# A change to a kernel

A Trainium2 kernel in Tile for eight cores. Each change is traced through the code before it is run; then its result is given, and at the end why.

## The inputs

From the reference program:

~~~python
kernel_name = 'mk_conv_preact_d2_conv_nchw256_d11418'
~~~

The reference program's inputs, by name, type and shape, before any split over the cores:

~~~text
x: bfloat16 [16, 256, 128, 128]
L0_conv_w1: bfloat16 [256, 256]
L0_conv_b1: bfloat16 [256]
L0_conv_w2: bfloat16 [256, 256]
L0_conv_b2: bfloat16 [256]
L1_conv_attn_w1: bfloat16 [64, 256]
L1_conv_attn_w2: bfloat16 [256, 64]
L1_conv_refine_w: bfloat16 [256, 1, 3, 3]
L1_conv_refine_b: bfloat16 [256]
~~~

## The kernel

This version passes the check below. Parts that the changes do not touch are left out, as marked.

~~~python
import numpy as np
import concourse.bass as bass
from concourse import mybir
from concourse.libnrt import get_dma_mask_from_physical, ArmIdentity
F32 = mybir.dt.float32
BF16 = mybir.dt.bfloat16
ACT = mybir.ActivationFunctionType
OP = mybir.AluOpType
ENG = mybir.EngineType
NB = 16
NLAND = 3
EPS = 1e-5
def input_shard_spec():
    return {}
def _arms(n=128):
    return {int(ArmIdentity(k, n=n).logical): ArmIdentity(k, n=n).pa for k in range(n)}
class Plan:
    HOP = 0.15
    def __init__(self, slots):
        self.tasks, self.slots = [], slots
    def add(self, name, eng, dur, fn, deps=(), prio=0, take=None, give=None):
        t = dict(name=name, eng=eng, dur=dur, fn=fn, prio=prio, take=take, give=give, n=len(self.tasks))
        t["deps"] = [d if isinstance(d, tuple) else (d, 0.0) for d in deps if d is not None]
        self.tasks.append(t)
        return t
    def order(self):
        free = {}
        slots = {k: [0.0] * n for k, n in self.slots.items()}
        users = {}
        for t in self.tasks:
            if t["give"] is not None:
                users[t["give"]["n"]] = users.get(t["give"]["n"], 0) + 1
        waiting = {t["n"]: len(t["deps"]) for t in self.tasks}
        after = {}
# ... lines 35 to 39 left out
        while ready:
# ... lines 41 to 56 left out
            t["start"], t["end"] = at, at + t["dur"]
            free[t["eng"]] = t["end"]
            if t["take"]:
                s = slots[t["take"]]
                s.remove(min(s))
            if t["give"] is not None:
                n = t["give"]["n"]
                users[n] -= 1
                last[n] = max(last.get(n, 0.0), t["end"])
                if not users[n]:
                    slots[t["give"]["take"]].append(last[n])
            out.append(t)
            for w in after.get(t["n"], ()):
# ... lines 70 to 72 left out
        assert len(out) == len(self.tasks), [t["name"] for t in self.tasks if "end" not in t][:8]
        out.sort(key=lambda t: (t["start"], t["n"]))
        return out
def kernel(tc, ins, outs):
    nc = tc.nc
    x, out = ins["x"], outs[0]
    xv = x.rearrange("b (h p) r w -> b p h r w", p=128)
    ov = out.rearrange(
        "b (h i c) (k j r) w -> b h j c k i (r w)", h=2, i=4, c=32, k=8, j=4, r=4
    )
    pid = nc.sync.partition_id()
    P = 128
    pidx = np.arange(P)
    table = np.concatenate(
        [
            (pidx[:, None] // 8 == pidx[None, :] // 8) / 8.0,
            (pidx[:, None] % 32 == pidx[None, :] % 32) / 64.0,
            (pidx[:, None] % 32 == pidx[None, :] % 32) * 1.0,
            (pidx[:, None] // 8 == pidx[None, :] // 8) / (8.0 * 16384),
            np.eye(P),
            (pidx[:, None] % 32 == np.arange(32)[None, :]) * 1.0,
            (pidx[:, None] // 32 == np.arange(4)[None, :]) * 1.0,
        ],
        axis=1,
# ... lines 97 to 111 left out
    ):
        nc.scalar.preload_act_table_set("natural_log_exp_and_others")
        kt = cp.tile([P, table.shape[1]], F32, name="kt")
        et = cp.tile([P, 4], F32, name="et")
        w1n = cp.tile([P, 2, 256], BF16, name="w1n")
        w2n = cp.tile([P, 2, 256], BF16, name="w2n")
        a1n = cp.tile([64, 256], BF16, name="a1n")
        a2n = cp.tile([P, 2, 64], BF16, name="a2n")
        bb = cp.tile([P, 2, 2], BF16, name="bb")
        rw = cp.tile([P, 2, 9], BF16, name="rw")
        xt = {}
        def load(b):
            t = xp.tile([P, 2, 18, 128], BF16, name="xt")
            xt[b] = t
            nc.sync.dma_start(out=t[:, :, 1:17, :], in_=xv[b, :, :, bass.ds(pid * 16, 16), :])
            nc.sync.dma_start(out=t[:, :, 0:1, :], in_=xv[b, :, :, bass.ds((pid * 16 + 127) % 128, 1), :])
            nc.sync.dma_start(out=t[:, :, 17:18, :], in_=xv[b, :, :, bass.ds((pid * 16 + 16) % 128, 1), :])
# ... lines 129 to 140 left out
        idb = cp.tile([P, P], BF16, name="idb")
        d32 = cp.tile([P, 32], BF16, name="d32")
        nc.vector.tensor_copy(idb[:], I128)
        nc.vector.tensor_copy(d32[:], D32)
        w1T = cp.tile([P, 2, 256], BF16, name="w1T")
        w2T = cp.tile([P, 2, 256], BF16, name="w2T")
        a1T = cp.tile([P, 2, 64], F32, name="a1T")
        a2T = cp.tile([64, 2, 128], F32, name="a2T")
        for wn, wT in ((w1n, w1T), (w2n, w2T)):
            for kh in range(2):
                ps = pp.tile([P, 512], F32, name="sm")
# ... lines 152 to 160 left out
        ps = pp.tile([P, 512], F32, name="sm")
        for kh in range(2):
            nc.tensor.matmul(ps[:, kh * 64 : kh * 64 + 64], lhsT=a1n[:, kh * 128 : kh * 128 + 128], rhs=idb[0:64, 0:64], start=True, stop=True)
        nc.vector.tensor_copy(a1T[:].rearrange("p a b -> p (a b)"), ps[:, 0:128])
        ps = pp.tile([P, 512], F32, name="sm")
        for oh in range(2):
            nc.tensor.matmul(ps[0:64, oh * 128 : oh * 128 + 128], lhsT=a2n[:, oh, :], rhs=idb[:], start=True, stop=True)
        nc.vector.tensor_copy(a2T[:].rearrange("p a b -> p (a b)"), ps[0:64, 0:256])
        wd = cp.tile([P, 2, 9, 32], BF16, name="wd")
        rwf = cp.tile([P, 2, 9], F32, name="rwf")
        nc.vector.tensor_copy(rwf[:], rw[:])
        for h in range(2):
            for t in range(9):
                nc.vector.tensor_scalar(wd[:, h, t, :], d32[:], rwf[:, h, t : t + 1], None, op0=OP.mult)
        bf = cp.tile([P, 2, 2], F32, name="bf")
        nc.vector.tensor_copy(bf[:], bb[:])
        zeros = cp.tile([P, 36], F32, name="zeros")
        nc.vector.memset(zeros[:], 0.0)
        FS = [6, 8, 8, 64]
        exch = [[cp.tile([P, 8, FS[s]], F32, name=f"ex{s}_{q}") for q in range(2)] for s in range(4)]
        own = [[cp.tile([P, FS[s]], F32, name=f"own{s}_{q}") for q in range(2)] for s in range(4)]
        for q in range(2):
            nc.vector.memset(own[0][q][:], 1.0)
        land = [cp.tile([P, 8, 4, 512], BF16, name=f"land{q}") for q in range(NLAND)]
        crx = [cp.tile([P, 8, 1], F32, name=f"crx{q}") for q in range(NLAND)]
        cro = [cp.tile([P, 1], F32, name=f"cro{q}") for q in range(NLAND)]
        outs_shared = [e[:] for s in exch for e in s] + [t[:] for t in land] + [t[:] for t in crx]
        order = tc.manual_schedule(engines={ENG.PE, ENG.DVE, ENG.Activation, ENG.Pool, ENG.SP})
        with (
            tc.collective(replica_groups=[list(range(8))], shared_outs=outs_shared, sems=8 + 2 * NLAND) as cc,
            order,
        ):
            landsem = cc.sems[8 : 8 + NLAND]
            credsem = cc.sems[8 + NLAND :]
            V, G_, A_ = nc.vector, nc.gpsimd, nc.scalar
            plan = Plan({"mm": 3, "sm": 2})
            EXCH, XY = 5.0, mybir.AxisListType.XY
            S = {}
            T = {}
            def exchange(s, b):
                q = b % 2
                sem = cc.sems[2 * s + q]
                inc = cc.remote_dma_broadcast_einops(
                    exch[s][q][:], own[s][q][:], remote_sem=sem, repeat="R p f -> S p R f"
                )
                cc.wait_inc(sem, inc, acquire=[exch[s][q][:]])
            def small(b, name, w):
                S[name, b] = sp.tile([P] + list(w), F32, name=name)
                return S[name, b]
            def rsqrt(dst, src):
                A_.activation(dst, src, ACT.Ln)
                A_.activation(dst, dst, ACT.Exp, scale=-0.5)
            def psum(pool, key):
                if pool == "mm":
                    S[key] = mp.tile([P, 2, 512], F32, name="mm")
                else:
                    S[key] = pp.tile([P, 512], F32, name="sm")
                return S[key]
            def task(key, eng, dur, fn, deps=(), lag=0.0, **kw):
                b = key[1]
                def go():
                    with nc.named_scope(f"{key[0][0].upper()}{b}"):
                        fn()
                deps = [d if isinstance(d[-1], float) else (d, 0.0) for d in deps if d is not None]
                deps = [(T[d], lat) for d, lat in deps if d[1] >= 0]
                if "give" in kw:
                    kw["give"] = T[kw["give"]]
                T[key] = plan.add(key, eng, dur, go, deps, prio=b + lag, **kw)
            def stage_a(b):
                t = xt
                for h in range(2):
                    for n in range(4):
                        def f(h=h, n=n):
                            if (h, n) == (0, 0):
                                S["st", b] = sp.tile([P, 2, 4, 6], F32, name="st0")
                            V.bn_stats(S["st", b][:, h, n, :], xt[b][:, h, 1 + 4 * n : 5 + 4 * n, :].rearrange("p r w -> p (r w)"))
                        task(("a_bn", b, h, n), "DVE", 0.6, f, [(("ld", b), 6.0)])
                    def f(h=h):
                        V.bn_aggr(own[0][b % 2][:, 3 * h + 1 : 3 * h + 3], S["st", b][:, h].rearrange("p a b -> p (a b)"))
                    task(("a_ag", b, h), "DVE", 0.1, f, [(("a_bn", b, h, 3), 0.15), ("c_1", b - 2)])
                task(("a_x", b), "Pool", 0.1, lambda: exchange(0, b), [("a_ag", b, 0), ("a_ag", b, 1)])
            def fold_tasks(b, st, wT, scale, mean, bias, first, sc_task, prev_conv):
                def f_ml():
                    ml = S["ml" + st, b] = sp.tile([P, 2, 2], BF16, name="ml" + st)
                    G_.tensor_copy(ml[:, :, 0], mean())
                    G_.tensor_tensor(ml[:, :, 1], mean(), ml[:, :, 0], op=OP.subtract)
                task((st + "_ml", b), "Pool", 0.3, f_ml, [first])
                def f_ws():
                    ws = S["ws" + st, b] = sp.tile([P, 2, 256], BF16, name="ws" + st, bufs=1)
                    for kh in range(2):
                        V.tensor_scalar(ws[:, kh, :], wT[:, kh, :], scale()[:, kh : kh + 1], None, op0=OP.mult)
                task((st + "_ws", b), "DVE", 0.3, f_ws, [sc_task] + prev_conv, lag=-0.5)
                def f_bp():
                    ps = psum("sm", ("bp" + st, b))
                    ws, ml = S["ws" + st, b], S["ml" + st, b]
                    for oh in range(2):
                        for kh in range(2):
                            nc.tensor.matmul(
                                ps[:, 2 * oh : 2 * oh + 2],
                                lhsT=ws[:, kh, oh * 128 : oh * 128 + 128],
                                rhs=ml[:, kh, :],
                                start=(kh == 0),
                                stop=(kh == 1),
                            )
                task((st + "_bp", b), "PE", 0.25, f_bp, [(st + "_ws", b), (st + "_ml", b)], lag=-0.5, take="sm")
                def f_bs():
                    bs = small(b, "bs" + st, [2])
                    pv = S["bp" + st, b][:, 0:4].rearrange("p (o l) -> p o l", l=2)
                    V.tensor_tensor(bs[:], bias, pv[:, :, 0], op=OP.subtract)
                    V.tensor_tensor(bs[:], bs[:], pv[:, :, 1], op=OP.subtract)
                task((st + "_bs", b), "DVE", 0.2, f_bs, [(st + "_bp", b)], lag=-0.5, give=(st + "_bp", b))
            def conv_unit(b, st, src, oh, u):
                def f():
                    ps = psum("mm", ("mm" + st, b, oh, u))
                    ws = S["ws" + st, b]
                    for kh in range(2):
                        for q in range(2):
                            r0 = 1 + 8 * u + 4 * q
                            nc.tensor.matmul(
                                ps[:, q, :],
                                lhsT=ws[:, kh, oh * 128 : oh * 128 + 128],
                                rhs=src()[:, kh, r0 : r0 + 4, :],
                                start=(kh == 0),
                                stop=(kh == 1),
                            )
                return f
            def conv_halo(b, st, src, oh):
                def f():
                    ps = psum("sm", ("sm" + st, b, oh))
                    ws = S["ws" + st, b]
                    for kh in range(2):
                        nc.tensor.matmul(
                            ps[:, 0:256],
                            lhsT=ws[:, kh, oh * 128 : oh * 128 + 128],
                            rhs=src()[:, kh, 0:18:17, :],
                            start=(kh == 0),
                            stop=(kh == 1),
                        )
                return f
            def stage_b(b):
                def f1():
                    mv = S["mv", b] = sp.tile([P, 2, 2], F32, name="mv0", bufs=4)
                    for h in range(2):
                        V.bn_aggr(mv[:, h, :], exch[0][b % 2][:, :, 3 * h : 3 * h + 3])
                    mean, var = mv[:, :, 0], mv[:, :, 1]
                    e4 = small(b, "e40", [4])
                    V.tensor_copy(e4[:, 0:2], mean)
                    V.tensor_tensor(e4[:, 2:4], mean, mean, op=OP.mult)
                    V.tensor_tensor(e4[:, 2:4], e4[:, 2:4], var, op=OP.add)
                task(("b_1", b), "DVE", 0.7, f1, [(("a_x", b), EXCH)], lag=-0.5)
                def f2():
                    ps = psum("sm", ("bg", b))
                    nc.tensor.matmul(ps[:, 0:4], lhsT=G, rhs=S["e40", b][:], start=True, stop=True)
                task(("b_2", b), "PE", 0.1, f2, [("b_1", b)], lag=-0.5, take="sm")
                def f3():
                    g4 = small(b, "g40", [4])
                    V.tensor_copy(g4[:], S["bg", b][:, 0:4])
                    sq = small(b, "sq0", [2])
                    V.tensor_tensor(sq[:], g4[:, 0:2], g4[:, 0:2], op=OP.mult)
                    V.tensor_tensor(sq[:], g4[:, 2:4], sq[:], op=OP.subtract)
                    sc = small(b, "sc0", [2])
                    V.tensor_scalar(sc[:], sq[:], EPS, EPS * EPS, op0=OP.mult, op1=OP.add)
                    V.tensor_tensor(sc[:], sc[:], S["mv", b][:, :, 1], op=OP.add)
                task(("b_3", b), "DVE", 0.7, f3, [("b_2", b)], lag=-0.5, give=("b_2", b))
                task(("b_4", b), "ACT", 0.4, lambda: rsqrt(S["sc0", b][:], S["sc0", b][:]), [("b_3", b)], lag=-0.5)
                fold_tasks(
                    b, "b", w1T, lambda: S["sc0", b], lambda: S["mv", b][:, :, 0], bf[:, 0, :], ("b_1", b), ("b_4", b),
                    [("b_pe", b - 1, 1, 1), ("b_hp", b - 1, 1)],
                )
                for oh in range(2):
                    for u in range(2):
                        free = [("c_pe", b - 1, 1, 1), ("c_hp", b - 1, 1)]
                        task(("b_pe", b, oh, u), "PE", 1.06, conv_unit(b, "b", lambda: xt[b], oh, u), [("b_bp", b)] + free, take="mm")
                        def f(oh=oh, u=u):
                            if (oh, u) == (0, 0):
                                S["ht", b] = wp.tile([P, 2, 18, 128], BF16, name="ht")
                            n = 2 * oh + u
                            A_.activation(
                                S["ht", b][:, oh, 1 + 8 * u : 9 + 8 * u, :].rearrange("p r w -> p (r w)"),
                                S["mmb", b, oh, u][:].rearrange("p a b -> p (a b)"),
                                ACT.Relu,
                                bias=S["bsb", b][:, oh : oh + 1],
                                accum_out=own[1][b % 2][:, n : n + 1],
                            )
                        task(("b_ev", b, oh, u), "ACT", 1.12, f, [("b_pe", b, oh, u), ("b_bs", b)] + free, give=("b_pe", b, oh, u))
                        def f(oh=oh, u=u):
                            n = 2 * oh + u
                            d = S["ht", b][:, oh, 1 + 8 * u : 9 + 8 * u, :].rearrange("p r w -> p (r w)")
                            jk = wp.tile([P, 1024], BF16, name="junk")
                            V.scalar_tensor_tensor(
                                jk[:], d, 1.0, d, op0=OP.mult, op1=OP.mult, accum_out=own[1][b % 2][:, 4 + n : 5 + n]
                            )
                        task(("b_sq", b, oh, u), "DVE", 1.15, f, [("b_ev", b, oh, u), ("d_1", b - 2)])
                    task(("b_hp", b, oh), "PE", 0.28, conv_halo(b, "b", lambda: xt[b], oh), [("b_bp", b), ("c_hp", b - 1, 1), ("b_pe", b, oh, 1)], lag=0.1, take="sm")
                    def f(oh=oh):
                        pv = S["smb", b, oh][:, 0:256].rearrange("p (r w) -> p r w", r=2)
                        A_.activation(S["ht", b][:, oh, 0:18:17, :], pv, ACT.Relu, bias=S["bsb", b][:, oh : oh + 1])
                    task(("b_he", b, oh), "ACT", 0.37, f, [("b_hp", b, oh), ("b_bs", b), ("b_ev", b, 0, 0)], lag=0.1, give=("b_hp", b, oh))
                task(("b_x", b), "Pool", 0.1, lambda: exchange(1, b), [("b_sq", b, oh, u) for oh in range(2) for u in range(2)])
            def gather_sums(s, b, name):
                rd = small(b, name, [2, 2])
                v = exch[s][b % 2][:].rearrange("p k (s o u) -> p (s o) k u", s=2, u=2)
                V.tensor_reduce(rd[:].rearrange("p a b -> p (a b)"), v, axis=XY, op=OP.add)
                return rd
            def stage_c(b):
                def f1():
                    rd = gather_sums(1, b, "rd1")
                    mv = small(b, "mv1", [2, 2])
                    V.tensor_scalar(mv[:], rd[:], 1.0 / 16384, None, op0=OP.mult)
                    sc = small(b, "sc1", [2])
                    V.tensor_tensor(sc[:], mv[:, 0, :], mv[:, 0, :], op=OP.mult)
                    V.tensor_tensor(sc[:], mv[:, 1, :], sc[:], op=OP.subtract)
                    V.tensor_scalar(sc[:], sc[:], 0.0, EPS, op0=OP.max, op1=OP.add)
                task(("c_1", b), "DVE", 0.7, f1, [(("b_x", b), EXCH)], lag=-0.5)
                task(("c_2", b), "ACT", 0.4, lambda: rsqrt(S["sc1", b][:], S["sc1", b][:]), [("c_1", b)], lag=-0.5)
                fold_tasks(
                    b, "c", w2T, lambda: S["sc1", b], lambda: S["mv1", b][:, 0, :], bf[:, 1, :], ("c_1", b), ("c_2", b),
                    [("c_pe", b - 1, 1, 1), ("c_hp", b - 1, 1)],
                )
                for oh in range(2):
                    for u in range(2):
                        free = [("f_pe", b - 2, 1, 1)]
                        need = [("c_bp", b), ("b_ev", b, 1, 1)] + free
                        task(("c_pe", b, oh, u), "PE", 1.06, conv_unit(b, "c", lambda: S["ht", b], oh, u), need, take="mm")
                        def f(oh=oh, u=u):
                            if (oh, u) == (0, 0):
                                S["x1", b] = wp.tile([P, 2, 18, 132], BF16, name="x1", bufs=2)
                            n = 2 * oh + u
                            A_.activation(
                                S["x1", b][:, oh, 1 + 8 * u : 9 + 8 * u, 2:130],
                                S["mmc", b, oh, u][:].rearrange("p a (r w) -> p (a r) w", w=128),
                                ACT.Relu,
                                bias=S["bsc", b][:, oh : oh + 1],
                                accum_out=own[2][b % 2][:, n : n + 1],
                            )
                        task(("c_ev", b, oh, u), "ACT", 1.12, f, [("c_pe", b, oh, u), ("c_bs", b)] + free, give=("c_pe", b, oh, u))
                        on_pool = oh == 0
                        def f(oh=oh, u=u, eng=G_ if on_pool else V):
                            r = slice(1 + 8 * u, 9 + 8 * u)
                            d = S["x1", b][:, oh, r, 2:130]
                            eng.tensor_tensor(d, d, xt[b][:, oh, r, :], op=OP.add)
                        task(("c_ad", b, oh, u), "Pool" if on_pool else "DVE", 2.0 if on_pool else 0.6, f, [("c_ev", b, oh, u)])
                        on_act = oh == 0
                        def f(oh=oh, u=u, on_act=on_act):
                            n = 2 * oh + u
                            d = S["x1", b][:, oh, 1 + 8 * u : 9 + 8 * u, 2:130]
                            o = own[2][b % 2][:, 4 + n : 5 + n]
                            jk = wp.tile([P, 1024], BF16, name="junka" if on_act else "junk")
                            jv = jk[:].rearrange("p (r w) -> p r w", w=128)
                            if on_act:
                                A_.activation(jv, d, ACT.Square, accum_out=o)
                            else:
                                V.scalar_tensor_tensor(jv, d, 1.0, d, op0=OP.mult, op1=OP.mult, accum_out=o)
                        task(("c_sq", b, oh, u), "ACT" if on_act else "DVE", 1.15, f, [("c_ad", b, oh, u)])
                    task(("c_hp", b, oh), "PE", 0.28, conv_halo(b, "c", lambda: S["ht", b], oh), [("c_bp", b), ("b_he", b, 1), ("c_pe", b, oh, 1)], lag=0.1, take="sm")
                    def f(oh=oh):
                        pv = S["smc", b, oh][:, 0:256].rearrange("p (r w) -> p r w", r=2)
                        A_.activation(S["x1", b][:, oh, 0:18:17, 2:130], pv, ACT.Relu, bias=S["bsc", b][:, oh : oh + 1])
                    task(("c_he", b, oh), "ACT", 0.37, f, [("c_hp", b, oh), ("c_bs", b), ("c_ev", b, 0, 0)], lag=0.1, give=("c_hp", b, oh))
                    def f(oh=oh):
                        d = S["x1", b][:, oh, 0:18:17, 2:130]
                        V.tensor_tensor(d, d, xt[b][:, oh, 0:18:17, :], op=OP.add)
                    task(("c_ha", b, oh), "DVE", 0.2, f, [("c_he", b, oh)], lag=0.1)
                task(("c_x", b), "Pool", 0.1, lambda: exchange(2, b), [("c_sq", b, oh, u) for oh in range(2) for u in range(2)])
            def stage_d(b):
                def f1():
                    rd = gather_sums(2, b, "rd2")
                    V.scalar_tensor_tensor(rd[:, 0, :], S["mv", b][:, :, 0], 16384.0, rd[:, 0, :], op0=OP.mult, op1=OP.add)
                task(("d_1", b), "DVE", 0.3, f1, [(("c_x", b), EXCH)], lag=-0.5)
                def f2():
                    ps = psum("sm", ("dg", b))
                    nc.tensor.matmul(ps[:, 0:4], lhsT=GN, rhs=S["rd2", b][:].rearrange("p a b -> p (a b)"), start=True, stop=True)
                task(("d_2", b), "PE", 0.1, f2, [("d_1", b)], lag=-0.5, take="sm")
                task(("d_3", b), "DVE", 0.1, lambda: V.tensor_copy(small(b, "g42", [4])[:], S["dg", b][:, 0:4]), [("d_2", b)], lag=-0.5, give=("d_2", b))
                def f4():
                    g4, t = S["g42", b], S["x1", b]
                    mo = small(b, "mo", [2, 2])
                    G_.tensor_copy(
                        t[:, :, :, 1:131:129],
                        g4[:, 0:2].rearrange("p (h a b) -> p h a b", a=1, b=1).broadcast_to([P, 2, 18, 2]),
                    )
                    for h in range(2):
                        G_.tensor_scalar(mo[:, h, :], et[:, 2:4], g4[:, h : h + 1], None, op0=OP.mult)
                def f5(h, e):
                    row = S["x1", b][:, h, 17 * e, 2:130]
                    G_.tensor_scalar(row, row, et[:, e : e + 1], S["mo", b][:, h, e : e + 1], op0=OP.mult, op1=OP.add)
# ... lines 447 to 449 left out
                def f6():
                    g4 = S["g42", b]
                    rs = small(b, "rs", [2])
                    V.tensor_tensor(rs[:], g4[:, 0:2], g4[:, 0:2], op=OP.mult)
                    V.tensor_tensor(rs[:], g4[:, 2:4], rs[:], op=OP.subtract)
                    V.tensor_scalar(rs[:], rs[:], 0.0, EPS, op0=OP.max, op1=OP.add)
                task(("d_6", b), "DVE", 0.4, f6, [("d_3", b)])
                task(("d_7", b), "ACT", 0.4, lambda: rsqrt(S["rs", b][:], S["rs", b][:]), [("d_6", b)])
                def f8():
                    pm = small(b, "pm", [2])
                    V.scalar_tensor_tensor(pm[:], S["rd2", b][:, 0, :], 1.0 / 16384, S["g42", b][:, 0:2], op0=OP.mult, op1=OP.subtract)
                    V.tensor_tensor(pm[:], pm[:], S["rs", b][:], op=OP.mult)
                task(("d_8", b), "DVE", 0.3, f8, [("d_7", b)])
                def f9():
                    ps = psum("sm", ("da", b))
                    for kh in range(2):
                        nc.tensor.matmul(ps[0:64, 0:1], lhsT=a1T[:, kh, :], rhs=S["pm", b][:, kh : kh + 1], start=(kh == 0), stop=(kh == 1))
                task(("d_9", b), "PE", 0.15, f9, [("d_8", b)], take="sm")
                def f10():
                    hid = S["hid", b] = sp.tile([64, 1], F32, name="hid")
                    V.tensor_copy(hid[:], S["da", b][0:64, 0:1])
                    V.scalar_tensor_tensor(hid[:], hid[:], 0.01, hid[:], op0=OP.mult, op1=OP.max)
                task(("d_10", b), "DVE", 0.3, f10, [("d_9", b)], give=("d_9", b))
                def f11():
                    ps = psum("sm", ("db", b))
                    for oh in range(2):
                        nc.tensor.matmul(ps[:, oh : oh + 1], lhsT=a2T[:, oh, :], rhs=S["hid", b][:], start=True, stop=True)
# ... lines 477 to 483 left out
                def f14():
                    ga = S["ga", b]
                    V.tensor_scalar(ga[:], ga[:], 1.0, None, op0=OP.add)
                    V.reciprocal(ga[:], ga[:])
                    V.tensor_tensor(ga[:], ga[:], S["rs", b][:], op=OP.mult)
                    g8 = small(b, "g8", [2, 4])
                    for h in range(2):
                        V.tensor_scalar(g8[:, h, :], K4, ga[:, h : h + 1], None, op0=OP.mult)
                task(("d_14", b), "DVE", 0.8, f14, [("d_13", b)])
                def f15():
                    ps = psum("sm", ("dm", b))
                    nc.tensor.matmul(ps[:, 0:8], lhsT=M, rhs=S["g8", b][:].rearrange("p a b -> p (a b)"), start=True, stop=True)
                task(("d_15", b), "PE", 0.1, f15, [("d_14", b)], take="sm")
                def f16():
                    gp = small(b, "gp", [2, 8])
                    V.tensor_copy(gp[:, 0, :], S["dm", b][:, 0:8])
                    V.tensor_tensor(gp[:, 1, :], gp[:, 0, :], gp[:, 0, :], op=OP.mult)
                task(("d_16", b), "DVE", 0.25, f16, [("d_15", b)], give=("d_15", b))
            TAPS = [1, 4, 7, 0, 3, 6, 2, 5, 8]
            def stage_e(b):
                ob = own[3][b % 2][:].rearrange("p (u f) -> p u f", f=8)
                for h in range(2):
                    for pr in range(2):
                        def f(h=h, pr=pr):
                            ps = psum("mm", ("mme", b, h, pr))
                            t = S["x1", b]
                            for n, tap in enumerate(TAPS):
                                dr, dc = tap // 3, tap % 3
                                for ii in range(2):
                                    i = 2 * pr + ii
                                    for j in range(4):
                                        nc.tensor.matmul(
                                            ps[32 * j : 32 * j + 32, ii, :].rearrange("p (r w) -> p r w", w=128),
                                            lhsT=wd[32 * i : 32 * i + 32, h, tap, :],
                                            rhs=t[32 * i : 32 * i + 32, h, 4 * j + dr : 4 * j + dr + 4, 1 + dc : 129 + dc],
                                            start=(n == 0),
                                            stop=(n == 8),
                                            skip_group_check=True,
                                        )
                        task(("e_pe", b, h, pr), "PE", 2.4, f, [("d_5", b, h), ("f_pe", b - 1, 1, 1)], take="mm")
                        free = []
                        u = 4 * h + 2 * pr
                        def f(h=h, pr=pr, u=u):
                            if u == 0:
                                S["ct", b] = wp.tile([P, 8, 512], BF16, name="ct")
                            A_.activation(S["ct", b][:, u : u + 2, :], S["mme", b, h, pr][:], ACT.Identity)
                        task(("e_ev", b, h, pr), "ACT", 1.0, f, [("e_pe", b, h, pr)] + free, give=("e_pe", b, h, pr))
                        def f(u=u):
                            for ii in range(2):
                                V.bn_stats(ob[:, u + ii, 0:6], S["ct", b][:, u + ii, :])
                        task(("e_bn", b, h, pr), "DVE", 1.25, f, [("e_ev", b, h, pr)])
                    def f(h=h):
                        raw = ob[:, 4 * h : 4 * h + 4, 0:6].rearrange("p u (e f) -> p u e f", f=3)
                        sq = small(b, f"sqc{h}", [4, 2])
                        V.tensor_tensor(sq[:], raw[:, :, :, 1], raw[:, :, :, 1], op=OP.mult)
                        V.scalar_tensor_tensor(
                            ob[:, 4 * h : 4 * h + 4, 6:8], raw[:, :, :, 2], 1.0 / 256, sq[:], op0=OP.mult, op1=OP.add
                        )
                    task(("e_q", b, h), "DVE", 0.3, f, [("e_bn", b, h, 0), ("e_bn", b, h, 1)])
                task(("e_x", b), "Pool", 0.1, lambda: exchange(3, b), [("e_q", b, 0), ("e_q", b, 1)])
            def stage_f(b):
                def f1():
                    ex = exch[3][b % 2][:].rearrange("p k (u f) -> p u k f", f=8)
                    ms = small(b, "ms", [2, 8])
                    raw = ex[:, :, :, 0:6].rearrange("p u k (e f) -> p u k e f", f=3)
                    V.tensor_reduce(ms[:, 0, :], raw[:, :, :, :, 1], axis=XY, op=OP.add)
                    V.tensor_reduce(ms[:, 1, :], ex[:, :, :, 6:8], axis=XY, op=OP.add)
                task(("f_1", b), "DVE", 0.45, f1, [(("e_x", b), EXCH)], lag=-0.5)
                def f2():
                    ps = psum("sm", ("fm", b))
                    nc.tensor.matmul(ps[:, 0:16], lhsT=M64, rhs=S["ms", b][:].rearrange("p a b -> p (a b)"), start=True, stop=True)
                task(("f_2", b), "PE", 0.1, f2, [("f_1", b)], lag=-0.5, take="sm")
                def f3():
                    me = small(b, "me", [2, 8])
                    V.tensor_copy(me[:].rearrange("p a b -> p (a b)"), S["fm", b][:, 0:16])
                    va = small(b, "va", [8])
                    gp = S["gp", b]
                    V.tensor_tensor(va[:], me[:, 0, :], me[:, 0, :], op=OP.mult)
                    V.tensor_tensor(va[:], me[:, 1, :], va[:], op=OP.subtract)
                    V.scalar_tensor_tensor(va[:], va[:], 0.0, gp[:, 1, :], op0=OP.max, op1=OP.mult)
                    V.tensor_scalar(va[:], va[:], EPS, None, op0=OP.add)
                task(("f_3", b), "DVE", 0.8, f3, [("f_2", b), ("d_16", b)], lag=-0.5, give=("f_2", b))
                task(("f_4", b), "ACT", 0.4, lambda: rsqrt(S["va", b][:], S["va", b][:]), [("f_3", b)], lag=-0.5)
                def f5():
                    sc = small(b, "scf", [8])
                    me = S["me", b]
                    V.tensor_tensor(sc[:], S["va", b][:], S["gp", b][:, 0, :], op=OP.mult)
                    s9 = small(b, "s9", [2, 8])
                    V.tensor_scalar(s9[:, 0, :], sc[:], 0.99, None, op0=OP.mult)
                    V.tensor_tensor(s9[:, 1, :], s9[:, 0, :], me[:, 0, :], op=OP.mult)
                    bi = small(b, "bif", [8])
                    V.scalar_tensor_tensor(bi[:], sc[:], -1.0, me[:, 0, :], op0=OP.mult, op1=OP.mult)
                task(("f_5", b), "DVE", 0.6, f5, [("f_4", b)], lag=-0.5)
                def f6(h):
                    if h == 0:
                        s1 = small(b, "s1", [8])
                        G_.tensor_scalar(s1[:], S["scf", b][:], 0.01, None, op0=OP.mult)
                        S["dgn", b] = sp.tile([P, 8, 128], BF16, name="dgn", bufs=1)
                    for u in range(4 * h, 4 * h + 4):
                        G_.tensor_scalar(S["dgn", b][:, u, :], idb[:], S["s1", b][:, u : u + 1], None, op0=OP.mult)
                for h in range(2):
                    task(("f_6", b, h), "Pool", 2.4, lambda h=h: f6(h), [("f_5", b), ("f_6", b, 0) if h else None, ("f_pe", b - 1, 1, 1)], lag=-0.4)
                for h in range(2):
                    s = (2 * b + h) % NLAND
                    U = 2 * b + h
                    def f(h=h):
                        o = S["mx", b, h] = wp.tile([P, 4, 512], BF16, name="mx", bufs=2)
                        s9 = S["s9", b]
                        for i in range(4):
                            u = 4 * h + i
                            V.tensor_scalar(
                                o[:, i, :], S["ct", b][:, u, :], s9[:, 0, u : u + 1], s9[:, 1, u : u + 1], op0=OP.mult, op1=OP.max
                            )
                    task(("f_mx", b, h), "DVE", 1.3, f, [("f_5", b), ("f_pe", b - 1, h, 1)], lag=-0.3)
                    for pr in range(2):
                        def f(h=h, pr=pr):
                            ps = psum("mm", ("mmf", b, h, pr))
                            t, c, o = S["x1", b], S["ct", b], S["mx", b, h]
                            for ii in range(2):
                                i = 2 * pr + ii
                                for j in range(4):
                                    nc.tensor.matmul(
                                        ps[32 * j : 32 * j + 32, ii, :].rearrange("p (r w) -> p r w", w=128),
                                        lhsT=d32[32 * i : 32 * i + 32, :],
                                        rhs=t[32 * i : 32 * i + 32, h, 4 * j + 1 : 4 * j + 5, 2:130],
                                        start=True,
                                        stop=False,
                                        skip_group_check=True,
                                    )
                            for lhs, rhs, stop in (("o", o, False), ("d", c, True)):
                                for ii in range(2):
                                    i = 2 * pr + ii
                                    u = 4 * h + i
                                    nc.tensor.matmul(
                                        ps[:, ii, :],
                                        lhsT=S["dgn", b][:, u, :] if stop else idb[:],
                                        rhs=c[:, u, :] if stop else o[:, i, :],
                                        start=False,
                                        stop=stop,
                                        skip_group_check=True,
                                    )
                        task(("f_pe", b, h, pr), "PE", 1.5, f, [("f_mx", b, h), ("f_6", b, h), ("store", *divmod(U - NLAND, 2))], take="mm")
                        def f(h=h, pr=pr, s=s):
                            for ii in range(2):
                                i = 2 * pr + ii
                                u = 4 * h + i
                                A_.activation(land[s][:, 0, i, :], S["mmf", b, h, pr][:, ii, :], ACT.Identity, bias=S["bif", b][:, u : u + 1])
                        task(("f_ev", b, h, pr), "ACT", 1.2, f, [("f_pe", b, h, pr), ("store", *divmod(U - NLAND, 2))], give=("f_pe", b, h, pr))
                    if U >= NLAND:
                        def f(s=s):
                            G_.tensor_copy(cro[s][:], land[s][:, 0, 3, 0:1])
                            S["inc", s] = cc.remote_dma_broadcast_einops(
                                crx[s][:], cro[s][:], remote_sem=credsem[s], repeat="R p f -> S p R f"
                            )
                        task(("f_cr", b, h), "Pool", 0.25, f, [("f_ev", b, h, 1)], lag=-0.5)
                    def f(h=h, s=s, U=U):
                        if U >= NLAND:
                            cc.wait_inc(credsem[s], S["inc", s], acquire=[crx[s][:]], block_collective=True)
                        deliver(b, h)
                    task(("f_dl", b, h), "Pool", 0.2, f, [(("f_cr", b, h), 4.0) if U >= NLAND else None, ("f_ev", b, h, 1)], lag=-0.5)
                    task(("store", b, h), "ST", 11.7, lambda: None, [(("f_dl", b, h), 8.0)])
            def deliver(b, h):
                s = (2 * b + h) % NLAND
                for arm in tc.SwitchCoreId(engines=[ENG.Pool, ENG.SP], n=128):
                    rank = arm.logical % 8
                    base = arm.logical - rank
                    root = phys[base]
                    if rank:
                        cc.remote_dma(
                            land[s][:, rank, :, :],
                            land[s][:, 0, :, :],
                            remote_sem=landsem[s],
                            pid=root.pnc,
                            routing_id=root.rid,
                            dma_engine_mask=get_dma_mask_from_physical(arm.pa.phys, root.phys),
                        )
                    else:
                        n = sum(
                            get_dma_mask_from_physical(phys[base + r].phys, root.phys).bit_count() for r in range(1, 8)
                        )
                        cc.wait_inc(landsem[s], n, acquire=[land[s][:]])
                        for j in range(4):
                            nc.sync.dma_start(out=ov[b, h, j], in_=land[s][32 * j : 32 * j + 32])
            for b in range(NB):
                if b:
                    task(("ld", b), "SP", 2.0, lambda b=b: load(b), [("c_ad", b - 3, 0, 1), ("c_ad", b - 3, 1, 1), ("c_ha", b - 3, 1)])
                else:
                    task(("ld", b), "SP", 0.1, lambda: None)
                stage_a(b)
                stage_b(b)
# ... lines 674 to 680 left out
~~~

## The check

Each version is built for the chip and then run in the instruction-level simulator with its race detector on. The run must end, and the outputs must be finite and agree with the reference within bounds. A version can fail by a data race, a semaphore race, a deadlock, NaN or inf, wrong values, a read of memory that it has not written, or a refusal by the build. The simulator fills memory that was never written with NaN and refuses most reads of bytes that still belong to an earlier tile. Tile gives a tile its slot at its first write; tiles of one tag take their slots in the order in which the code first writes them, while other ready work may be reordered; a deadlock over slots is found when the kernel is built.

## Change 1, to the kernel above

~~~diff
--- before.py
+++ after.py
@@ -8,7 +8,7 @@
 OP = mybir.AluOpType
 ENG = mybir.EngineType
 NB = 16
-NLAND = 3
+NLAND = 4
 EPS = 1e-5
 def input_shard_spec():
     return {}
@@ -78,7 +78,7 @@
     x, out = ins["x"], outs[0]
     xv = x.rearrange("b (h p) r w -> b p h r w", p=128)
     ov = out.rearrange(
-        "b (h i c) (k j r) w -> b h j c k i (r w)", h=2, i=4, c=32, k=8, j=4, r=4
+        "b (h a i c) (k j r) w -> b h a j c k i (r w)", h=2, a=2, i=2, c=32, k=8, j=4, r=4
     )
     pid = nc.sync.partition_id()
     P = 128
@@ -181,9 +181,9 @@
         own = [[cp.tile([P, FS[s]], F32, name=f"own{s}_{q}") for q in range(2)] for s in range(4)]
         for q in range(2):
             nc.vector.memset(own[0][q][:], 1.0)
-        land = [cp.tile([P, 8, 4, 512], BF16, name=f"land{q}") for q in range(NLAND)]
-        crx = [cp.tile([P, 8, 1], F32, name=f"crx{q}") for q in range(NLAND)]
-        cro = [cp.tile([P, 1], F32, name=f"cro{q}") for q in range(NLAND)]
+        land = [cp.tile([P, 8, 2, 512], BF16, name=f"land{q}") for q in range(NLAND)]
+        crx = [cp.tile([1, 8, 1], F32, name=f"crx{q}") for q in range(NLAND)]
+        cro = [cp.tile([1, 1], F32, name=f"cro{q}") for q in range(NLAND)]
         outs_shared = [e[:] for s in exch for e in s] + [t[:] for t in land] + [t[:] for t in crx]
         order = tc.manual_schedule(engines={ENG.PE, ENG.DVE, ENG.Activation, ENG.Pool, ENG.SP})
         with (
@@ -194,7 +194,7 @@
             credsem = cc.sems[8 + NLAND :]
             V, G_, A_ = nc.vector, nc.gpsimd, nc.scalar
             plan = Plan({"mm": 3, "sm": 2})
-            EXCH, XY = 5.0, mybir.AxisListType.XY
+            EXCH, XY = 7.0, mybir.AxisListType.XY
             S = {}
             T = {}
             def exchange(s, b):
@@ -329,11 +329,11 @@
                 )
                 for oh in range(2):
                     for u in range(2):
-                        free = [("c_pe", b - 1, 1, 1), ("c_hp", b - 1, 1)]
+                        free = [("c_pe", b - 2, 1, 1), ("c_hp", b - 2, 1)]
                         task(("b_pe", b, oh, u), "PE", 1.06, conv_unit(b, "b", lambda: xt[b], oh, u), [("b_bp", b)] + free, take="mm")
                         def f(oh=oh, u=u):
                             if (oh, u) == (0, 0):
-                                S["ht", b] = wp.tile([P, 2, 18, 128], BF16, name="ht")
+                                S["ht", b] = wp.tile([P, 2, 18, 128], BF16, name="ht", bufs=2)
                             n = 2 * oh + u
                             A_.activation(
                                 S["ht", b][:, oh, 1 + 8 * u : 9 + 8 * u, :].rearrange("p r w -> p (r w)"),
@@ -351,7 +351,7 @@
                                 jk[:], d, 1.0, d, op0=OP.mult, op1=OP.mult, accum_out=own[1][b % 2][:, 4 + n : 5 + n]
                             )
                         task(("b_sq", b, oh, u), "DVE", 1.15, f, [("b_ev", b, oh, u), ("d_1", b - 2)])
-                    task(("b_hp", b, oh), "PE", 0.28, conv_halo(b, "b", lambda: xt[b], oh), [("b_bp", b), ("c_hp", b - 1, 1), ("b_pe", b, oh, 1)], lag=0.1, take="sm")
+                    task(("b_hp", b, oh), "PE", 0.28, conv_halo(b, "b", lambda: xt[b], oh), [("b_bp", b), ("c_hp", b - 2, 1), ("b_pe", b, oh, 1)], lag=0.1, take="sm")
                     def f(oh=oh):
                         pv = S["smb", b, oh][:, 0:256].rearrange("p (r w) -> p r w", r=2)
                         A_.activation(S["ht", b][:, oh, 0:18:17, :], pv, ACT.Relu, bias=S["bsb", b][:, oh : oh + 1])
@@ -379,12 +379,12 @@
                 )
                 for oh in range(2):
                     for u in range(2):
-                        free = [("f_pe", b - 2, 1, 1)]
+                        free = [("f_pe", b - 3, 1, 1)]
                         need = [("c_bp", b), ("b_ev", b, 1, 1)] + free
                         task(("c_pe", b, oh, u), "PE", 1.06, conv_unit(b, "c", lambda: S["ht", b], oh, u), need, take="mm")
                         def f(oh=oh, u=u):
                             if (oh, u) == (0, 0):
-                                S["x1", b] = wp.tile([P, 2, 18, 132], BF16, name="x1", bufs=2)
+                                S["x1", b] = wp.tile([P, 2, 18, 132], BF16, name="x1", bufs=3)
                             n = 2 * oh + u
                             A_.activation(
                                 S["x1", b][:, oh, 1 + 8 * u : 9 + 8 * u, 2:130],
@@ -411,7 +411,7 @@
                                 A_.activation(jv, d, ACT.Square, accum_out=o)
                             else:
                                 V.scalar_tensor_tensor(jv, d, 1.0, d, op0=OP.mult, op1=OP.mult, accum_out=o)
-                        task(("c_sq", b, oh, u), "ACT" if on_act else "DVE", 1.15, f, [("c_ad", b, oh, u)])
+                        task(("c_sq", b, oh, u), "ACT" if on_act else "DVE", 1.15, f, [("c_ad", b, oh, u), ("f_1", b - 2) if oh else None])
                     task(("c_hp", b, oh), "PE", 0.28, conv_halo(b, "c", lambda: S["ht", b], oh), [("c_bp", b), ("b_he", b, 1), ("c_pe", b, oh, 1)], lag=0.1, take="sm")
                     def f(oh=oh):
                         pv = S["smc", b, oh][:, 0:256].rearrange("p (r w) -> p r w", r=2)
@@ -520,12 +520,12 @@
                                             stop=(n == 8),
                                             skip_group_check=True,
                                         )
-                        task(("e_pe", b, h, pr), "PE", 2.4, f, [("d_5", b, h), ("f_pe", b - 1, 1, 1)], take="mm")
+                        task(("e_pe", b, h, pr), "PE", 2.4, f, [("d_5", b, h), ("f_pe", b - 2, 1, 1)], take="mm")
                         free = []
                         u = 4 * h + 2 * pr
                         def f(h=h, pr=pr, u=u):
                             if u == 0:
-                                S["ct", b] = wp.tile([P, 8, 512], BF16, name="ct")
+                                S["ct", b] = wp.tile([P, 8, 512], BF16, name="ct", bufs=2)
                             A_.activation(S["ct", b][:, u : u + 2, :], S["mme", b, h, pr][:], ACT.Identity)
                         task(("e_ev", b, h, pr), "ACT", 1.0, f, [("e_pe", b, h, pr)] + free, give=("e_pe", b, h, pr))
                         def f(u=u):
@@ -584,66 +584,71 @@
                 for h in range(2):
                     task(("f_6", b, h), "Pool", 2.4, lambda h=h: f6(h), [("f_5", b), ("f_6", b, 0) if h else None, ("f_pe", b - 1, 1, 1)], lag=-0.4)
                 for h in range(2):
-                    s = (2 * b + h) % NLAND
-                    U = 2 * b + h
-                    def f(h=h):
-                        o = S["mx", b, h] = wp.tile([P, 4, 512], BF16, name="mx", bufs=2)
-                        s9 = S["s9", b]
-                        for i in range(4):
-                            u = 4 * h + i
-                            V.tensor_scalar(
-                                o[:, i, :], S["ct", b][:, u, :], s9[:, 0, u : u + 1], s9[:, 1, u : u + 1], op0=OP.mult, op1=OP.max
+                    for pr in range(2):
+                        f_unit(b, h, pr)
+            def f_unit(b, h, pr):
+                U = 4 * b + 2 * h + pr
+                s = U % NLAND
+                u0 = 4 * h + 2 * pr
+                prev = lambda k: ((U - k) // 4, (U - k) // 2 % 2, (U - k) % 2)
+                def f():
+                    o = S["mx", U] = wp.tile([P, 2, 512], BF16, name="mx", bufs=3)
+                    s9 = S["s9", b]
+                    for ii in range(2):
+                        u = u0 + ii
+                        V.tensor_scalar(
+                            o[:, ii, :], S["ct", b][:, u, :], s9[:, 0, u : u + 1], s9[:, 1, u : u + 1], op0=OP.mult, op1=OP.max
+                        )
+                task(("f_mx", b, h, pr), "DVE", 0.65, f, [("f_5", b), ("f_pe", *prev(3))], lag=-0.3)
+                def f():
+                    ps = psum("mm", ("mmf", b, h, pr))
+                    t, c, o = S["x1", b], S["ct", b], S["mx", U]
+                    for ii in range(2):
+                        i = 2 * pr + ii
+                        for j in range(4):
+                            nc.tensor.matmul(
+                                ps[32 * j : 32 * j + 32, ii, :].rearrange("p (r w) -> p r w", w=128),
+                                lhsT=d32[32 * i : 32 * i + 32, :],
+                                rhs=t[32 * i : 32 * i + 32, h, 4 * j + 1 : 4 * j + 5, 2:130],
+                                start=True,
+                                stop=False,
+                                skip_group_check=True,
                             )
-                    task(("f_mx", b, h), "DVE", 1.3, f, [("f_5", b), ("f_pe", b - 1, h, 1)], lag=-0.3)
-                    for pr in range(2):
-                        def f(h=h, pr=pr):
-                            ps = psum("mm", ("mmf", b, h, pr))
-                            t, c, o = S["x1", b], S["ct", b], S["mx", b, h]
-                            for ii in range(2):
-                                i = 2 * pr + ii
-                                for j in range(4):
-                                    nc.tensor.matmul(
-                                        ps[32 * j : 32 * j + 32, ii, :].rearrange("p (r w) -> p r w", w=128),
-                                        lhsT=d32[32 * i : 32 * i + 32, :],
-                                        rhs=t[32 * i : 32 * i + 32, h, 4 * j + 1 : 4 * j + 5, 2:130],
-                                        start=True,
-                                        stop=False,
-                                        skip_group_check=True,
-                                    )
-                            for lhs, rhs, stop in (("o", o, False), ("d", c, True)):
-                                for ii in range(2):
-                                    i = 2 * pr + ii
-                                    u = 4 * h + i
-                                    nc.tensor.matmul(
-                                        ps[:, ii, :],
-                                        lhsT=S["dgn", b][:, u, :] if stop else idb[:],
-                                        rhs=c[:, u, :] if stop else o[:, i, :],
-                                        start=False,
-                                        stop=stop,
-                                        skip_group_check=True,
-                                    )
-                        task(("f_pe", b, h, pr), "PE", 1.5, f, [("f_mx", b, h), ("f_6", b, h), ("store", *divmod(U - NLAND, 2))], take="mm")
-                        def f(h=h, pr=pr, s=s):
-                            for ii in range(2):
-                                i = 2 * pr + ii
-                                u = 4 * h + i
-                                A_.activation(land[s][:, 0, i, :], S["mmf", b, h, pr][:, ii, :], ACT.Identity, bias=S["bif", b][:, u : u + 1])
-                        task(("f_ev", b, h, pr), "ACT", 1.2, f, [("f_pe", b, h, pr), ("store", *divmod(U - NLAND, 2))], give=("f_pe", b, h, pr))
+                    for ii in range(2):
+                        nc.tensor.matmul(ps[:, ii, :], lhsT=idb[:], rhs=o[:, ii, :], start=False, stop=False, skip_group_check=True)
+                    for ii in range(2):
+                        u = u0 + ii
+                        nc.tensor.matmul(
+                            ps[:, ii, :], lhsT=S["dgn", b][:, u, :], rhs=c[:, u, :], start=False, stop=True, skip_group_check=True
+                        )
+                task(("f_pe", b, h, pr), "PE", 1.5, f, [("f_mx", b, h, pr), ("f_6", b, h), ("store", *prev(NLAND))], take="mm")
+                def f():
+                    for ii in range(2):
+                        A_.activation(
+                            land[s][:, 0, ii, :], S["mmf", b, h, pr][:, ii, :], ACT.Identity, bias=S["bif", b][:, u0 + ii : u0 + ii + 1]
+                        )
+                if U >= NLAND:
+                    def f_cr():
+                        G_.memset(land[s][0:1, 0, 0, 0:1], 1.0)
+                        G_.tensor_copy(cro[s][:], land[s][0:1, 0, 0, 0:1])
+                        S["inc", s] = cc.remote_dma_broadcast_einops(
+                            crx[s][:], cro[s][:], remote_sem=credsem[s], repeat="R p f -> S p R f"
+                        )
+                    task(("f_cr", b, h, pr), "Pool", 0.25, f_cr, [("store", *prev(NLAND))], lag=-0.5)
+                task(
+                    ("f_ev", b, h, pr), "ACT", 1.2, f, [("f_pe", b, h, pr), ("f_cr", b, h, pr) if U >= NLAND else None],
+                    give=("f_pe", b, h, pr),
+                )
+                def f():
                     if U >= NLAND:
-                        def f(s=s):
-                            G_.tensor_copy(cro[s][:], land[s][:, 0, 3, 0:1])
-                            S["inc", s] = cc.remote_dma_broadcast_einops(
-                                crx[s][:], cro[s][:], remote_sem=credsem[s], repeat="R p f -> S p R f"
-                            )
-                        task(("f_cr", b, h), "Pool", 0.25, f, [("f_ev", b, h, 1)], lag=-0.5)
-                    def f(h=h, s=s, U=U):
-                        if U >= NLAND:
-                            cc.wait_inc(credsem[s], S["inc", s], acquire=[crx[s][:]], block_collective=True)
-                        deliver(b, h)
-                    task(("f_dl", b, h), "Pool", 0.2, f, [(("f_cr", b, h), 4.0) if U >= NLAND else None, ("f_ev", b, h, 1)], lag=-0.5)
-                    task(("store", b, h), "ST", 11.7, lambda: None, [(("f_dl", b, h), 8.0)])
-            def deliver(b, h):
-                s = (2 * b + h) % NLAND
+                        cc.wait_inc(credsem[s], S["inc", s], acquire=[crx[s][:]], block_collective=True)
+                    deliver(b, h, pr, s)
+                task(
+                    ("f_dl", b, h, pr), "Pool", 0.2, f,
+                    [(("f_cr", b, h, pr), EXCH) if U >= NLAND else None, ("f_ev", b, h, pr)], lag=-0.5,
+                )
+                task(("store", b, h, pr), "ST", 5.85, lambda: None, [(("f_dl", b, h, pr), 6.0)])
+            def deliver(b, h, pr, s):
                 for arm in tc.SwitchCoreId(engines=[ENG.Pool, ENG.SP], n=128):
                     rank = arm.logical % 8
                     base = arm.logical - rank
@@ -663,7 +668,7 @@
                         )
                         cc.wait_inc(landsem[s], n, acquire=[land[s][:]])
                         for j in range(4):
-                            nc.sync.dma_start(out=ov[b, h, j], in_=land[s][32 * j : 32 * j + 32])
+                            nc.sync.dma_start(out=ov[b, h, pr, j], in_=land[s][32 * j : 32 * j + 32])
             for b in range(NB):
                 if b:
                     task(("ld", b), "SP", 2.0, lambda b=b: load(b), [("c_ad", b - 3, 0, 1), ("c_ad", b - 3, 1, 1), ("c_ha", b - 3, 1)])
~~~

### Trace

1. The hunks in order.
   - `NLAND` 3→4: semaphores become 8 + 8 = 16, with four `land`/`crx`/`cro` slots.
   - `ov` splits channels as `h a i c`.
   - `land` becomes `[P, 8, 2, 512]`; `crx` and `cro` shrink to one partition.
   - `EXCH` 5→7: plan timing only.
   - `ht` gets 2 buffers, with `b_pe`/`b_ev`/`b_hp` waiting on batch b-2.
   - `x1` gets 3, with `c_pe`/`c_ev` waiting on `f_pe` of b-3.
   - `c_sq` with oh=1 gains `("f_1", b - 2)`.
   - `ct` gets 2, with `e_pe` waiting on `f_pe` of b-2.
   - Stage f becomes units U = 4b+2h+pr; `mx` is halved with 3 buffers; `f_cr` moves ahead of `f_ev` and starts with a memset.
   - `deliver` stores `ov[b, h, pr, j]`.

2. Space per partition. `land` goes from 3·32768 to 4·16384, a drop of 32768. `ht` adds at most 9216, `x1` adds 9504, `ct` adds at most 8192. `mx` goes from 8192 to 6144. The net is a decrease, so space is closed.

3. Shapes. 256 = 2·2·2·32. `ov[b, h, pr, j]` has dims c, k, i, (r w) = 32, 8, 2, 512, and `land[s][32 * j : 32 * j + 32]` is `[32, 8, 2, 512]`. Channel group 2·pr+ii is the `i = 2 * pr + ii` used for the matmuls. The values go to the right rows.

4. Indices. U=0: `prev(3)` starts with -3//4 = -1 and is dropped by `d[1] >= 0`. U=4: `prev(4)` = (0,0,0). U=30: `prev(4)` is 26 = (6,1,0). U=63: `prev(4)` is 59 = (14,1,1). The inner name `f_cr` does not replace `f` before `f_ev` is registered. `EXCH` is a float, so the lag tuple parses. No key is missing among the printed lines.

5. Slots. `mx` of U reuses that of U-3, and `f_mx` waits on `f_pe` of `prev(3)`, its reader. `ct` of b reuses b-2, guarded through `e_pe` on `f_pe(b-2,1,1)`. `x1` of b reuses b-3, with the same guard in `free`. `ht` of b reuses b-2, guarded by `c_pe` and `c_hp`. Each first write follows the old tile's last planned reader, so no slot cycle appears. Part of `order` is left out.

6. Does exchange 2 still know that peers have read `exch[2]` of b-2? `c_sq(b,1,·)` follows `f_1(b-2)` on DVE. That needs every peer's exchange 3 of b-2, sent after the peer's `d_1(b-2)`. Exchange 3 of b follows exchange 2 of b through `d_1`, and peers sent that one after `f_1(b-2)`. The added dependency replaces what the looser `free` removed, for the data and for the semaphores alike.

7. PSUM accumulation in `f_unit`. Four `start=True` matmuls cover all four quadrants of bank ii, then two full-width accumulations follow. Per the Trainium skill's PSUM page, a first matmul clears bits over its bank and written quadrants only. The quadrants are disjoint, so the sums hold.

8. The credit. Formerly `f_cr` followed `f_ev` and read `land[s][:, 0, 3, 0:1]` on 128 partitions. `f_ev` overwrites `land[s][:, 0, ...]` on all partitions, so on the root it had to wait for all four store DMAs of the previous use. The credit therefore meant that the entire slot had been read.

9. Now `f_cr` does `G_.memset(land[s][0:1, 0, 0, 0:1], 1.0)`, copies that element to `cro`, and broadcasts. For U=4, s=0, the root's earlier readers of slot 0 are:
   - j=0: partitions 0–31
   - j=1: 32–63
   - j=2: 64–95
   - j=3: 96–127

   The memset touches partition 0 only, so its bytes overlap just the j=0 store. The plan dependency `("store", ...)` runs `lambda: None`; it places `f_cr` by estimated time and waits for nothing on the machine.

10. Is j=0 finishing enough for j=1..3? All four are issued from SP in order. The Trainium skill's DMA page says completion is not FIFO per issuing engine and that the ordering available to a kernel is each DMA's completion semaphore. Even in-order completion would leave j=0 as the earliest, which says nothing of the later three.

11. Does another line hold the remote writers? A sender's `f_dl(4)` waits on `credsem[0]`, whose root contribution may leave after j=0. Then `cc.remote_dma(land[s][:, rank, :, :], ...)` writes partitions 0–127 on the root. The root's `f_ev(4)` does wait for all four stores, because it writes all partitions, but it now runs after `f_cr`, and the sender never waits for the root's `f_ev`. So writes to `land[0][32:128, rank]` are unordered with reads by stores j=1..3. The same holds for U=30 (s=2) and U=63 (s=3).

12. One reservation: the stores sit in a `SwitchCoreId` arm. If leaving it made later accesses wait for every DMA inside, the three stores would be covered. No printed line shows such a wait; a block scheduled as a unit does not by itself mean that its DMAs have completed.

13. Credit semaphore reuse. Core X may send the credit for U+4 once its own source read for U ends. Could that meet Y's wait for U? Both run the same Pool order, and an exchange planned between `f_dl(U)` and `f_cr(U+4)` would order them. Near the end, with `e` of batch 15 possibly ahead of `f` of 14, one may be missing. The omitted lines of `order` leave this open.

14. Deadlock. Root Pool's memset waits on stores of U-4, gated by senders' `f_dl(U-4)`, which needs credits issued earlier in the same order. No cycle. The memset before `f_ev` is overwritten by it, so the 1.0 does not reach the output.

15. Weighing. The narrowed memset loses the ordering against three of the four stores, first exposed at U=4. The credit semaphore is a weaker, schedule-dependent concern. The forecast is a data race on `land`, with the arm's exit behaviour as the main uncertainty.

Verdict before the run: it fails with a data race (chance of passing: 40 in 100).

### Result

The version failed with a data race.

~~~text
concourse.bass_interp.WorkerRaceCondition: Worker process crashed during simulation: 1 (exit code 1)
Worker 1 raised bass_rust.RaceCondition: Multi-core race on land0_211: prior op issued by core 0, current op issued by core 1 (detected on core 0)
WRITE(land0_211) without proper synchronization with prior op READ(land0_211) that updates DMAHW1_88 to 64, but this WRITE only waited on DMAHW1_88 >= 48. The prior op is SDMA packets on HWDGE queue of SP (qSPDynamicHW) engines 0,1,2,3,4,5,6,7,8,9,10,11,12,13,14,15 (#17 on engine 0).
Prior Instruction I-1791 :  SP DMACopy wait:S[DMAHW1_88]>=48 out=[dt.bfloat16@out_set+512:[[2048, 256], [524288, 2], [1, 512]]] in=[dt.bfloat16@land0_211_set+262144:[[8192, 32], [512, 16], [1, 512]]] queue=qSPDynamicHW mode=Copy oob_is_err=True cce_op=AluOpType.bypass single_packet=False ant_dge_precooked=False  update:S[DMAHW1_88]+=16 layer=timed_kernel/F0
Current Instruction I-2864 :  PL RemoteDMAHostgenTriggerAnt wait:S[monotonic_255]>=R[Pool_monotonic_255_cnt] out=[dt.bfloat16@land0_211_set+1024:[[8192, 128], [1, 1024]]] in=[dt.bfloat16@land0_211_set:[[8192, 128], [1, 1024]]] local_sem_update=SyncUpdate(sync_type='semaphore', id=117, ant_name='DMAHOSTGEN0_88', update_mode='sem-add-imm', update_value=16, update_reg=None) dma_engine_masks=[65535] alu_ops=[0] n_srcs=[1] n_dsts=[1] dst_core_ids=[4] dst_routing_ids=[0] dst_write_sems=[109] dst_write_sem_names=['collective_8_88'] src_core_ids=[256] src_read_sems=[256] src_read_sem_names=['']  layer [cut]
Prior Instruction Traceback:
File "kernel.py", line 684, in kernel
t["fn"]()
File "kernel.py", line 223, in go
fn()
File "kernel.py", line 645, in f
deliver(b, h, pr, s)
File "kernel.py", line 671, in deliver
nc.sync.dma_start(out=ov[b, h, pr, j], in_=land[s][32 * j : 32 * j + 32])
~~~

## Trying a fix

Steps 9 to 11 found this fault. The prior read is store j=1 of `land0_211`, whose offset 262144 is 32 rows of 8192 and which takes `DMAHW1_88` to 64. Core 1's remote write inherits only 48, because the memset in `f_cr` overlaps j=0 alone.

~~~diff
--- before.py
+++ after.py
@@ -630,5 +630,5 @@
                 if U >= NLAND:
                     def f_cr():
-                        G_.memset(land[s][0:1, 0, 0, 0:1], 1.0)
+                        G_.memset(land[s][:, 0, 0, 0:1], 1.0)
                         G_.tensor_copy(cro[s][:], land[s][0:1, 0, 0, 0:1])
                         S["inc", s] = cc.remote_dma_broadcast_einops(
~~~

The memset now overlaps all four stores, in partitions 0–31, 32–63, 64–95 and 96–127, so Pool cannot send the credit before all have read the slot. `f_ev` still overwrites every 1.0, and no space or semaphore is added. The waits concern only stores of U-4, so no cycle appears. The remaining risk is step 13: a non-root credit for U+4 may be unordered with a peer's wait for U, on `credsem` or `crx`. Chance of passing: 68 in 100.

The patched version failed with a data race.

~~~text
concourse.bass_interp.WorkerRaceCondition: Worker process crashed during simulation: 1 (exit code 1), 2 (exit code 1), 3 (exit code 1), 4 (exit code 1), 5 (exit code -15), 6 (exit code 1), 8 (exit code 1)
Worker 1 raised bass_rust.RaceCondition: Multi-core race on crx2_217: prior op issued by core 2, current op issued by core 2 (detected on core 0)
WRITE(crx2_217) without proper synchronization with prior op WRITE(crx2_217) that updates collective_14_88 to 12, but this WRITE only waited on collective_14_88 >= 0.
[cut]
~~~

### A second try, on top of the first

The first patch held: `land0_211` is gone and the fault of step 13 shows. On `crx2_217` core 2 writes one unit's credit while its earlier write, which took `collective_14_88` to 12, is known only as >= 0. `collective_14_88` is `credsem[2]`, since 8 + 4 + 2 = 14. Take U=10 after U=6: core 2 sends its U=10 credit once its own use of the slot by U=6 is over. That does not show that core 0 has passed its wait for U=6. The change set this off by moving `f_cr` ahead of `f_ev`, with only `store` before it. A credit for U has to follow every peer's wait for U-4. If it follows this core's `f_dl` of U-2, that blocking wait has counted each peer's U-2 credit, which by the same rule follows the peer's `f_dl` of U-4. This needs no further semaphore or buffer.

~~~diff
--- before.py
+++ after.py
@@ -635,5 +635,5 @@
                             crx[s][:], cro[s][:], remote_sem=credsem[s], repeat="R p f -> S p R f"
                         )
-                    task(("f_cr", b, h, pr), "Pool", 0.25, f_cr, [("store", *prev(NLAND))], lag=-0.5)
+                    task(("f_cr", b, h, pr), "Pool", 0.25, f_cr, [("store", *prev(NLAND)), ("f_dl", *prev(2))], lag=-0.5)
                 task(
                     ("f_ev", b, h, pr), "ACT", 1.2, f, [("f_pe", b, h, pr), ("f_cr", b, h, pr) if U >= NLAND else None],
~~~

`f_dl` waits with `block_collective=True`, so later sends inherit the peers' progress. For U=8, the wait for U=6 counts credits sent after each peer's wait for U=4; U=4 to 7 are first uses of their slots. The new edges lead only to smaller units, so no cycle of credits follows, and space is unchanged. The plan shifts, however, and a later `f_ev` could meet reuse of a small tile whose pool size is not printed. Chance of passing: 80 in 100.

The patched version passed the check.

The last run confirms both patches together on the simulator; it was not run on a chip. They cure both faults: the credit follows all reads of the slot and, through the wait for U-2, every peer's wait for U-4. The patch gives up sending a credit before `f_dl` of U-2. "U=4 to 7 are first uses of their slots" is false: U=0 to 3 are; U=4 to 7 carry the first credits. "A credit for U has to follow every peer's wait for U-4" is too strict: order behind the increments which that wait counts would also do. That the edge puts `f_dl` of U-2 ahead of `f_cr` on Pool rests in part on the left-out lines of `order`. No run tested the `f_dl` edge alone.

## Why change 1 failed

The rule for the slot comes from the Trainium skill's DMA page: completion semaphores give the order, and issue order does not. In the starting kernel the credit followed `f_ev`, which rewrites rank 0 of the slot on all partitions and so waited for all four stores.

The second fault has its own rule. A peer's increment that a `>=` wait did not count is safe only if it is ordered after that wait, or after the increments that the wait counted. A credit increment for U therefore needs order behind the peer's wait for U-4 or behind the increments which that wait counts, and its write into `crx` needs order behind the earlier write there. One core's finished source read gives neither. In the starting kernel each `f_cr` also followed the `f_ev` of its own unit, and through `f_5` and `f_1` that batch's exchange 3. That this later place kept its credits in order is likely, but it rests on the left-out planner lines.

On a chip the missing order is real: a late store can read overwritten bytes, though whether timing ever exposes it is not run.

The trace in hindsight. The forecast was right. Steps 9 to 11 decided it, and the blamed store is one of the three that they predicted. The result settles step 12's doubt: leaving the `SwitchCoreId` arm supplied no wait for that store. Step 13's doubt was real as well: with only the memset widened, the next run stopped on the credit itself, so step 15 gave that concern too little weight. One sentence in step 13 claims too much: `exchange` calls `cc.wait_inc` without `block_collective`, so its count holds later accesses of `exch`, and the call itself does not hold Pool. An exchange between `f_dl(U)` and `f_cr(U+4)` would therefore order the two only if Pool also came to know of its arrivals before `f_cr(U+4)`, for example through a Pool instruction that depends on the received data. The patched version needs no such exchange, because the wait in `f_dl` is a blocking one.

To carry over. When the access that guards a cross-core credit is narrowed, check that it still overlaps every DMA whose read the credit vouches for, or that another wait orders the credit after that DMA; here overlap with the first of four stores said nothing about the later three. When a credit is moved earlier, check also that it still follows every peer's wait for the previous credit on the same semaphore and buffer, or the increments and writes which that wait covers.
